# A change to a kernel

A Trainium2 kernel in raw Bass. Each change is traced through the code before it is run; then its result is given, and at the end why.

## The inputs

From the reference program:

~~~python
kernel_name = 'mk_decoder_postln_d4_seqx_r4_c4b520'
~~~

The reference program's inputs, by name, type and shape:

~~~text
x: float32 [8, 256, 256]
ctx_1024: float32 [8, 77, 256]
L0_attn_qkv_w: float32 [256, 768]
L0_attn_qkv_b: float32 [768]
L0_attn_w1_write: float32 [256, 64]
L0_attn_w2_write: float32 [256, 64]
L0_attn_w1_read: float32 [256, 64]
L0_attn_w2_read: float32 [256, 64]
L0_attn_kv_geo_w: float32 [256, 512]
L0_attn_out_w: float32 [256, 256]
L0_attn_out_b: float32 [256]
L0_attn_kv_gate: float32 []
L0_attn_mem_scale: float32 [16]
L0_attn_decay_logits: float32 [16]
L0_xattn_ln1_w: float32 [256]
L0_xattn_ln1_b: float32 [256]
L0_xattn_ln2_w: float32 [256]
L0_xattn_ln2_b: float32 [256]
L0_xattn_Wq: float32 [256, 1024]
L0_xattn_Wkv: float32 [256, 2048]
L0_xattn_Wo: float32 [1024, 256]
L0_ffn_router_w: float32 [256, 8]
L0_ffn_w1: float32 [8, 256, 256]
L0_ffn_w2: float32 [8, 256, 256]
L0_ffn_shared_gate_up: float32 [256, 512]
L0_ffn_shared_down: float32 [256, 256]
L0_ffn_shared_gate_w: float32 [256, 1]
L1_attn_Wq: float32 [256, 256]
L1_attn_bq: float32 [256]
L1_attn_Wk: float32 [256, 256]
L1_attn_bk: float32 [256]
L1_attn_Wv: float32 [256, 256]
L1_attn_bv: float32 [256]
L1_xattn_ln1_g: float32 [256]
L1_xattn_ln1_b: float32 [256]
L1_xattn_ln2_g: float32 [256]
L1_xattn_ln2_b: float32 [256]
L1_xattn_Wq: float32 [256, 1024]
L1_xattn_Wkv: float32 [256, 2048]
L1_xattn_Wo: float32 [1024, 256]
L1_ffn_expert_sel: float32 [16, 256]
L1_ffn_keys: float32 [16, 256, 64]
L1_ffn_values: float32 [16, 64, 256]
L1_ffn_route_scale: float32 [1]
L2_attn_Wq_w: float32 [256, 256]
L2_attn_Wq_b: float32 [256]
L2_attn_Wk_w: float32 [256, 256]
L2_attn_Wk_b: float32 [256]
L2_attn_Wv_w: float32 [256, 256]
L2_attn_Wv_b: float32 [256]
L2_attn_Wo_w: float32 [256, 256]
L2_attn_Wo_b: float32 [256]
L2_xattn_Wq: float32 [256, 256]
L2_xattn_bq: float32 [256]
L2_xattn_Wk: float32 [256, 256]
L2_xattn_bk: float32 [256]
L2_xattn_Wv: float32 [256, 256]
L2_xattn_bv: float32 [256]
L2_xattn_Wp: float32 [256, 256]
L2_xattn_bp: float32 [256]
L2_ffn_rhs: float32 [256, 256]
L3_attn_W_in: float32 [1024, 256]
L3_attn_b_in: float32 [1024]
L3_attn_W_gate: float32 [512, 256]
L3_attn_b_gate: float32 [512]
L3_attn_W_out: float32 [256, 512]
L3_attn_b_out: float32 [256]
L3_attn_A_log: float32 [512, 16]
L3_attn_B_mat: float32 [512, 16]
L3_attn_C_mat: float32 [512, 16]
L3_attn_D_vec: float32 [512]
L3_xattn_Wq: float32 [256, 256]
L3_xattn_bq: float32 [256]
L3_xattn_Wk: float32 [256, 256]
L3_xattn_bk: float32 [256]
L3_xattn_Wv: float32 [256, 256]
L3_xattn_bv: float32 [256]
L3_xattn_Wo: float32 [256, 256]
L3_xattn_bo: float32 [256]
L3_ffn_gate_w: float32 [256, 8]
L3_ffn_w1: float32 [8, 256, 1024]
L3_ffn_w2: float32 [8, 1024, 256]
~~~

## The kernel

This version passes the check below. Parts that the changes do not touch are left out, as marked.

~~~python
from collections import namedtuple
from contextlib import ExitStack
import numpy as np
import concourse.bass as bass
from concourse import mybir
F32 = mybir.dt.float32
BF16 = mybir.dt.bfloat16
I32 = mybir.dt.int32
U32 = mybir.dt.uint32
ALU = mybir.AluOpType
ACT = mybir.ActivationFunctionType
AX = mybir.AxisListType
P = 128
B = 8
T = 256
D = 256
C = D // P
TT = T // P
# ... lines 19 to 23 left out
CTX = 77
EPS = 1e-5
MASKED = -1e30
BANK = 512
W_COLS = 9984
DH16 = D // H
HB = 64
# ... lines 31 to 46 left out
    at, out = 0, {}
# ... lines 48 to 51 left out
CONST = columns([("ident", 128), ("causal", 128), ("causal_t", 128), ("block", 128), ("tri", 128), ("ones", 128),
# ... lines 53 to 58 left out
SCAN = columns([("wx", C * P), ("wd", C * P), ("wg", C * P), ("bx", 1), ("bd", 1), ("bg", 1), ("a_log", 16),
# ... lines 60 to 76 left out
def part(image, table, name, chunks=None):
    at, n = table[name]
    v = image[:, at:at + n]
    return v.rearrange("p (c n) -> p c n", c=chunks) if chunks else v
def tail_dve(nc, S, dve, meanwhile=None):
    for tt in range(TT):
        nc.vector.bn_stats(S.bst[:, tt, :], S.ysb[:, tt, :])
    dve.drain()
    for tt in range(TT):
        last = nc.vector.bn_aggr(S.mv[:, tt, :], S.bst[:, tt, :])
# ... lines 87 to 93 left out
    for tt in range(TT):
        last = nc.vector.tensor_scalar(S.yn[:, tt, :], S.ysb[:, tt, :], S.mv[:, tt, 0:1], S.rstd[:, tt:tt + 1],
                                       ALU.subtract, ALU.mult)
# ... lines 97 to 105 left out
def tail_pool(nc, S, pool, b):
# ... lines 107 to 109 left out
    nc.gpsimd.tensor_copy(S.x_nat[:, bass.ds(b * TT, TT), :], S.yn[:]).then_inc(S.yn_free, 1)
# ... lines 111 to 114 left out
        for tt in range(TT):
# ... lines 116 to 118 left out
def tail_act(nc, S, act, slot, b):
# ... lines 120 to 122 left out
    nc.scalar.activation(S.x_t[:, :, bass.ds(b * T, T)],
                         S.O[:, slot, :].rearrange("p (c t) -> p c t", c=C), ACT.Copy).then_inc(S.o_free[slot], 1)
def pool_residual(nc, S, pool, b, bias=None):
    pool.wait_ge(S.xres_free, 1)
    pool.sem_inc(S.xres_free, -1)
    x = S.x_nat[:, bass.ds(b * TT, TT), :]
    if bias is None:
        nc.gpsimd.tensor_copy(S.xres[:], x).then_inc(S.xres_ready, 1)
    else:
        for tt in range(TT):
            last = nc.gpsimd.tensor_tensor(S.xres[:, tt, :], S.x_nat[:, bass.ds(b * TT + tt, 1), :].rearrange("p a d -> p (a d)"), bias, ALU.add)
        last.then_inc(S.xres_ready, 1)
def dve_output(nc, S, dve, slot, meanwhile=None):
    dve.wait_ge(S.y_full, 1)
    dve.sem_inc(S.y_full, -1)
    dve.wait_ge(S.xres_ready, 1)
    dve.sem_inc(S.xres_ready, -1)
    nc.vector.tensor_tensor(S.ysb[:], S.O[:, slot, :].rearrange("p (t d) -> p t d", t=TT), S.xres[:], ALU.add)\
        .then_inc(S.o_free[slot], 1)
    dve.drain().then_inc(S.xres_free, 1)
    tail_dve(nc, S, dve, meanwhile)
def sync_x(nc, S, sp, b):
    sp.wait_ge(S.xc_free, 1)
    sp.sem_inc(S.xc_free, -1)
    sp.dma_start(S.xc[:, :, 1:1 + T], S.x_t[:, :, bass.ds(b * T, T)]).then_inc(S.xc_ready, 16)
def prefetch(nc, S, sp, k):
    if k < len(PACK):
        n = sum(w for _, w in PACK[k].values())
        sp.dma_start(S.arena[k % 2][:, 0:n], S.packs[k]).then_inc(S.weights_ready[k], 16)
Marks = namedtuple("Marks", "setup pads v_sb v_full k_full k_sb k_dma q_full q_sb q_dma s_full max_done neg_full neg_sb "
                            "neg_dma st_full exp_done pv_full attn_ready y_full yn_ready yt_full xt_done ln_stat "
# ... lines 154 to 160 stand in the diff
def cross16(nc, S, k, scale):
    W, TB, M = S.arena[k % 2], PACK[k], S.marks
    used = sum(n for _, n in TB.values())
    NK = B * CTX
    with ExitStack() as ctx:
        def sb(name, shape, dt=F32):
            return ctx.enter_context(nc.sbuf_tensor(f"{name}_{k}", shape, dt))
        v2 = W[:, used:used + B * H * 32].rearrange("p (b h m) -> p b h m", b=B, h=H)
        k_pad = W[:, used + B * H * 32:used + B * H * 32 + 4 * NK].rearrange("p (c n) -> p c n", c=4)
        prob_t = sb("prob_t", [P, C, 4, 2, T])
# ... lines 171 to 180 left out
        def bank(j):
            return S.R[:, j // 2, j % 2 * BANK:(j % 2 + 1) * BANK]
# ... lines 183 to 205 left out
        def _(pe):
# ... lines 207 to 231 left out
            def scores(b, qt):
                if qt == 0:
# ... lines 234 to 238 left out
                    else:
                        pe.wait_ge(M.exp_done, 2 * (b - 1))
# ... lines 241 to 254 left out
            def scores_t(b, t):
                if t == 0:
# ... lines 257 to 259 left out
                    else:
                        pe.wait_ge(M.exp_done, 2 * b)
                else:
                    pe.wait_ge(M.exp_done, 2 * b + 1)
# ... lines 264 to 269 left out
            def product(b, t):
                pe.wait_ge(M.exp_done, 2 * b + t + 1)
# ... lines 272 to 284 left out
                if t == 1:
                    last.then_inc(M.pv_full, 1)
            def output(b):
                pe.wait_ge(M.attn_ready, b + 1)
                if b >= 1:
                    pe.wait_ge(M.xt_done, b)
                for tt in range(TT):
                    for t in range(C):
                        last = nc.tensor.matmul(S_y[:, tt * D:(tt + 1) * D], attn_t[:, b % 2, t, tt * P:(tt + 1) * P], wo[:, t, :],
                                                start=(t == 0), stop=(t == C - 1))
                last.then_inc(M.y_full, 1)
            def transposed(b):
                pe.wait_ge(M.yn_ready, b + 1)
                for c in range(C):
                    for tt in range(TT):
                        last = nc.tensor.transpose(S_y[:, (c * TT + tt) * P:(c * TT + tt + 1) * P],
                                                   S.x_nat[:, b * TT + tt, c * P:(c + 1) * P], S.ident)
                last.then_inc(M.yt_full, 1)
# ... lines 303 to 339 left out
        def _(act):
            bk = part(W, TB, "bk")
            def queries(b):
                act.wait_ge(M.q_full, b + 1)
                for t in range(C):
                    last = nc.scalar.activation(q_pad[:, b % 3, 2 * t, :], S_q[:, t * T:(t + 1) * T], ACT.Identity,
                                                bias=bq_s[:, t:t + 1], scale=scale)
# ... lines 347 to 354 left out
            def transposed(b):
                act.wait_ge(M.yt_full, b + 1)
                nc.scalar.activation(S.x_t[:, :, b * T:(b + 1) * T], S_y.rearrange("p (c t) -> p c t", c=C), ACT.Copy)\
                    .then_inc(M.xt_done, 1)
# ... lines 359 to 382 left out
        def _(dve):
# ... lines 384 to 396 left out
            def residual(b):
                dve.wait_ge(M.y_full, b + 1)
                dve.wait_ge(M.xres_ready, b + 1)
                nc.vector.tensor_tensor(S.ysb[:], S_y.rearrange("p (t d) -> p t d", t=TT), xres[:, b % 2, :, :], ALU.add)
                dve.drain()
                for tt in range(TT):
                    nc.vector.bn_stats(S.bst[:, tt, :], S.ysb[:, tt, :])
                dve.drain()
                for tt in range(TT):
                    last = nc.vector.bn_aggr(S.mv[:, tt, :], S.bst[:, tt, :])
                last.then_inc(M.ln_stat, 1)
            def normalised(b):
                dve.wait_ge(M.rstd_ready, b + 1)
                for tt in range(TT):
                    last = nc.vector.tensor_scalar(S.x_nat[:, b * TT + tt, :], S.ysb[:, tt, :], S.mv[:, tt, 0:1],
                                                   S.rstd[:, tt:tt + 1], ALU.subtract, ALU.mult)
                last.then_inc(M.yn_ready, 1)
# ... lines 414 to 420 left out
            for pair in range(B // 2):
                dve.wait_ge(M.v_full, pair + 1)
                for s in range(2):
                    heads = S.O[0:CTX, pair % 2, :].rearrange("p (b g m) -> p b g m", b=2, m=32)[:, :, :, 16 * s:16 * s + 16]
                    bias = bv[0:CTX, :].rearrange("p (g m) -> p g m", m=32)[:, :, 16 * s:16 * s + 16]
# ... lines 426 to 446 left out
        def _(pool):
            bo = part(W, TB, "bo")
            def residual(b):
                for tt in range(TT):
                    last = nc.gpsimd.tensor_tensor(xres[:, b % 2, tt, :], S.x_nat[:, b * TT + tt, :], bo, ALU.add)
                last.then_inc(M.xres_ready, 1)
# ... lines 453 to 465 left out
def causal16(nc, S, k, scale):
    W, TB, M = S.arena[k % 2], PACK[k], S.marks
    used = sum(n for _, n in TB.values())
    with ExitStack() as ctx:
        def sb(name, shape, dt=F32):
            return ctx.enter_context(nc.sbuf_tensor(f"{name}_{k}", shape, dt))
# ... lines 472 to 513 left out
        def _(pe):
# ... lines 515 to 540 left out
            def scores(b, f):
# ... lines 542 to 559 left out
                for j in range(4):
                    last = nc.tensor.matmul(bank(j).rearrange("p (m n) -> p m n", m=m)[:, :, n - P:n], S.ident_b,
                                            causal.unsqueeze(1).to_broadcast([P, m, P]), start=False, stop=True,
                                            skip_group_check=True)
# ... lines 564 to 573 left out
            def scores_t(b, f):
# ... lines 575 to 582 left out
                for i, c in enumerate(range(4) if f == 2 else (2 * f, 2 * f + 1)):
                    for j in range(4):
                        nc.tensor.matmul(bank(j)[:, i * n:(i + 1) * n], k_pad[32 * j:32 * j + 17, b % 3, c, kt * P:(kt + 1) * P],
                                         q_pad[32 * j:32 * j + 17, b % 3, c, kt * P:T], start=(i == 0), stop=False,
                                         skip_group_check=True)
                m = BANK // n
                for j in range(4):
                    last = nc.tensor.matmul(bank(j).rearrange("p (m n) -> p m n", m=m)[:, :, 0:P], S.ident_b,
                                            causal_t.unsqueeze(1).to_broadcast([P, m, P]), start=False, stop=True,
                                            skip_group_check=True)
# ... lines 593 to 624 left out
            def transposed(b):
                pe.wait_ge(M.yn_ready, b + 1)
                if b + 4 < B:
                    pe.wait_ge(M.v_sb, b + 5)
                for c in range(C):
                    for tt in range(TT):
                        last = nc.tensor.transpose(S_y[:, (c * TT + tt) * P:(c * TT + tt + 1) * P],
                                                   S.x_nat[:, b * TT + tt, c * P:(c + 1) * P], S.ident)
                last.then_inc(M.yt_full, 1)
# ... lines 634 to 711 left out
            def transposed(b):
                act.wait_ge(M.yt_full, b + 1)
                nc.scalar.activation(S.x_t[:, :, b * T:(b + 1) * T], S_y.rearrange("p (c t) -> p c t", c=C), ACT.Copy)\
                    .then_inc(M.xt_done, 1)
# ... lines 716 to 777 left out
            def normalised(b):
                dve.wait_ge(M.rstd_ready, b + 1)
                for tt in range(TT):
                    last = nc.vector.tensor_scalar(S.x_nat[:, b * TT + tt, :], S.ysb[:, tt, :], S.mv[:, tt, 0:1],
                                                   S.rstd[:, tt:tt + 1], ALU.subtract, ALU.mult)
                last.then_inc(M.yn_ready, 1)
# ... lines 784 to 812 left out
            def residual(b):
                for tt in range(TT):
                    last = nc.gpsimd.tensor_tensor(xres[:, b % 2, tt, :], S.x_nat[:, b * TT + tt, :], bo, ALU.add)
                last.then_inc(M.xres_ready, 1)
# ... lines 817 to 831 left out
    W, TB, M = S.arena[k % 2], PACK[k], S.marks
    used = sum(n for _, n in TB.values())
    with ExitStack() as ctx:
        def sb(name, shape, dt=F32):
            return ctx.enter_context(nc.sbuf_tensor(f"{name}_{k}", shape, dt))
# ... lines 837 to 1052 left out
            def transposed(b):
                act.wait_ge(M.yt_full, b + 1)
                nc.scalar.activation(S.x_t[:, :, b * T:(b + 1) * T], S_y.rearrange("p (c t) -> p c t", c=C), ACT.Copy)\
                    .then_inc(M.xt_done, 1)
# ... lines 1057 to 1116 left out
            def normalised(b):
                dve.wait_ge(M.rstd_ready, b + 1)
                for tt in range(TT):
                    last = nc.vector.tensor_scalar(S.x_nat[:, b * TT + tt, :], S.ysb[:, tt, :], S.mv[:, tt, 0:1],
                                                   S.rstd[:, tt:tt + 1], ALU.subtract, ALU.mult)
                last.then_inc(M.yn_ready, 1)
# ... lines 1123 to 1159 left out
    W, TB, M = S.arena[k % 2], PACK[k], S.marks
    spare = S.arena[(k + 1) % 2]
    used = sum(n for _, n in TB.values())
# ... lines 1163 to 1165 left out
        at = [(i, name) for i in range(-AHEAD, B + 4) for name, of in jobs.items() if 0 <= i + of < B]
# ... lines 1167 to 1171 left out
        def sb(name, shape, dt=F32):
            return ctx.enter_context(nc.sbuf_tensor(f"{name}_{k}", shape, dt))
# ... lines 1174 to 1187 left out
        state = scratch(RT * T).rearrange("p (j t) -> p j t", j=RT)
# ... lines 1189 to 1393 left out
            def output(b):
                pe.wait_ge(M.attn_ready, b + 1)
                mixed_free(b + 3, "out")
                for tt in range(TT):
                    for t in range(C):
                        last = nc.tensor.matmul(S_y[:, tt * D:(tt + 1) * D], attn_t[:, b % 2, t, tt * P:(tt + 1) * P], wo[:, t, :],
                                                start=(t == 0), stop=(t == C - 1))
                last.then_inc(M.yd_full, 1)
            def transposed(b):
                pe.wait_ge(M.yn_ready, b + 1)
                mixed_free(b + 4, "tail")
                for c in range(C):
                    for tt in range(TT):
                        last = nc.tensor.transpose(S_y[:, (c * TT + tt) * P:(c * TT + tt + 1) * P],
                                                   S.x_nat[:, b * TT + tt, c * P:(c + 1) * P], S.ident)
                last.then_inc(M.ya_full, 1)
# ... lines 1410 to 1515 left out
            def transposed(b):
                mixed_full()
                nc.scalar.activation(S.x_t[:, :, b * T:(b + 1) * T], S_y.rearrange("p (c t) -> p c t", c=C), ACT.Copy)\
                    .then_inc(M.yb_done, 1)
# ... lines 1520 to 1629 left out
            def normalised(b):
                dve.wait_ge(M.rstd_ready, b + 1)
                for tt in range(TT):
                    last = nc.vector.tensor_scalar(S.x_nat[:, b * TT + tt, :], S.ysb[:, tt, :], S.mv[:, tt, 0:1],
                                                   S.rstd[:, tt:tt + 1], ALU.subtract, ALU.mult)
                last.then_inc(M.yn_ready, 1)
# ... lines 1636 to 1686 left out
            def residual(b):
                for tt in range(TT):
                    last = nc.gpsimd.tensor_tensor(xres[:, b % 2, tt, :], S.x_nat[:, b * TT + tt, :], bo, ALU.add)
                last.then_inc(M.xres_ready, 1)
# ... lines 1691 to 1722 left out
    W, TB, M = S.arena[k % 2], PACK[k], S.marks
    spare = S.arena[(k + 1) % 2]
    used = sum(n for _, n in TB.values())
# ... lines 1726 to 1741 left out
        at = PERCEIVER_JOBS.index(name)
        return job_at[b, at // 3, at % 3] + 1
    with ExitStack() as ctx:
        def sb(name, shape, dt=F32):
            return ctx.enter_context(nc.sbuf_tensor(f"{name}_{k}", shape, dt))
        q_t = [spare[:, 0:HP * T].rearrange("p (h t) -> p h t", h=HP), sb("q_t", [P, HP, T])[:]]
        at = HP * T
# ... lines 1749 to 1771 left out
        S_o, S_x = S.O[:, 0, :], S.O[:, 1, :]
# ... lines 1773 to 2038 left out
            def normalised(b):
                dve.wait_ge(M.rstd_ready, b + 1)
                for tt in range(TT):
                    last = nc.vector.tensor_scalar(S.x_nat[:, b * TT + tt, :], S.ysb[:, tt, :], S.mv[:, tt, 0:1],
                                                   S.rstd[:, tt:tt + 1], ALU.subtract, ALU.mult)
                last.then_inc(M.yn_ready, 1)
# ... lines 2045 to 2141 left out
    for tt in range(B * TT):
# ... lines 2143 to 2148 left out
    for tt in range(NT):
        nc.vector.max(top[:, tt, :], prob[:, tt, :])
    dve.drain()
    for tt in range(NT):
# ... lines 2153 to 2168 left out
def moe_silu(nc, S, k):
    W, TB = S.arena[k % 2], PACK[k]
    E, FC, NT = 8, 2, B * TT
    with ExitStack() as ctx:
        def sb(name, shape, dt=F32):
            return ctx.enter_context(nc.sbuf_tensor(f"{name}_{k}", shape, dt))
# ... lines 2175 to 2177 left out
        top = sb("top", [P, NT, 8])
# ... lines 2179 to 2191 left out
        def _(pe):
# ... lines 2193 to 2205 left out
            def outputs(src, w, slot):
# ... lines 2207 to 2332 left out
def moe_relu(nc, S, k):
    W, TB = S.arena[k % 2], PACK[k]
    E, EH, CHOSEN, NT = 16, 64, 4, B * TT
    HC = E * EH // P
    with ExitStack() as ctx:
        def sb(name, shape, dt=F32):
            return ctx.enter_context(nc.sbuf_tensor(f"{name}_{k}", shape, dt))
        prob = sb("prob", [P, NT, E])
        top = sb("top", [P, NT, 8])
# ... lines 2342 to 2357 left out
        def _(pe):
# ... lines 2359 to 2372 left out
            def outputs():
# ... lines 2374 to 2423 left out
        def _(dve):
# ... lines 2425 to 2447 left out
            with dve.Fori(0, B) as b:
# ... lines 2449 to 2458 left out
                dve.wait_ge(S.y_full, 1)
                dve.sem_inc(S.y_full, -1)
# ... lines 2461 to 2468 left out
def int8_product(nc, S, k):
    W, TB = S.arena[k % 2], PACK[k]
    with ExitStack() as ctx:
        def sb(name, shape, dt=F32):
            return ctx.enter_context(nc.sbuf_tensor(f"{name}_{k}", shape, dt))
# ... lines 2474 to 2488 left out
        def _(pe):
# ... lines 2490 to 2502 left out
            def product():
# ... lines 2504 to 2517 left out
                last.then_inc(S.y_full, 1)
# ... lines 2519 to 2528 left out
        def _(act):
            act.wait_ge(S.at_full, 1)
            act.sem_inc(S.at_full, -1)
            nc.scalar.activation(rhs_q[:].rearrange("p c n -> p (c n)"), S.O[:, 0, :], ACT.Copy).then_inc(S.o_free[0], 1)
            act.wait_ge(S.at_full, 1)
            act.sem_inc(S.at_full, -1)
            nc.scalar.activation(rhs_scale[:], S.O[:, 1, 0:D], ACT.Copy).then_inc(S.o_free[1], 1)
            act.drain().then_inc(S.setup_act, 1)
            def rows():
                act.wait_ge(S.at_full, 1)
                act.sem_inc(S.at_full, -1)
                nc.scalar.activation(lhs_q[:].rearrange("p c t -> p (c t)"), S.O[:, 0, :], ACT.Copy).then_inc(S.o_free[0], 1)
# ... lines 2541 to 2546 left out
        def _(dve):
            def quantise(out, x, scale, inv):
# ... lines 2549 to 2552 left out
                nc.vector.reciprocal(inv[:], scale[:])
# ... lines 2554 to 2560 left out
            def rows(b):
                quantise(lhs_i, S.x_nat[:, bass.ds(b * TT, TT), :], row_scale, row_inv).then_inc(S.q_full, 1)
            def output(b, meanwhile=None):
                dve.wait_ge(S.y_full, 1)
                dve.sem_inc(S.y_full, -1)
                for tt in range(TT):
                    last = nc.vector.scalar_tensor_tensor(S.ysb[:, tt, :], S.O[:, 0, tt * D:(tt + 1) * D], row_scale[:, tt:tt + 1],
# ... lines 2568 to 2570 left out
                nc.vector.tensor_tensor(S.ysb[:], S.ysb[:], S.x_nat[:, bass.ds(b * TT, TT), :], ALU.add)
# ... lines 2572 to 2575 left out
            for nb in range(C):
                nc.vector.tensor_copy(col_wide[:, nb, :], col_scale[:, nb:nb + 1].to_broadcast([P, P]))
            dve.drain().then_inc(S.setup_dve, 1)
            dve.wait_ge(S.setup_act, 1)
            dve.sem_inc(S.setup_act, -1)
            rows(0)
            with dve.Fori(0, B - 1) as b:
                output(b, lambda: rows(b + 1))
            output(B - 1)
        @block.gpsimd
# ... lines 2586 to 2640 stand in the diff
            prefetch(nc, S, sp, k + 1)
# ... lines 2642 to 2847 stand in the diff
                dve.drain()
                for tt in range(TT):
                    last = nc.vector.bn_aggr(S.mv[:, tt, :], S.bst[:, tt, :])
                last.then_inc(M.ln_stat, 1)
            def normalised(b):
                dve.wait_ge(M.rstd_ready, b + 1)
                for tt in range(TT):
# ... lines 2855 to 2896 stand in the diff
        def _(pool):
            for b in range(B):
                pool.wait_ge(M.ln_stat, b + 1)
                nc.gpsimd.tensor_scalar(S.rstd[:], S.mv[:, :, 1], EPS, None, ALU.add)
                pool.drain()
                nc.gpsimd.tensor_tensor(S.rstd[:], S.rstd[:], part(S.const, CONST, "neg_half")[:, 0:TT], ALU.pow)\
                    .then_inc(M.rstd_ready, 1)
            settle(pool, M.ln_stat, B)
def moe_capacity(nc, S, k, out):
    W, TB = S.arena[k % 2], PACK[k]
# ... lines 2907 to 2913 left out
    with ExitStack() as ctx:
        def sb(name, shape, dt=F32):
            return ctx.enter_context(nc.sbuf_tensor(f"{name}_{k}", shape, dt))
        prob = sb("prob", [P, NT, E3])
        total = sb("total", [P, NT])
        top = sb("top", [P, NT, 8])
# ... lines 2920 to 2931 left out
        to = sb("to", [P, NT], U32)
        back = sb("back", [P, NT], U32)
        gates = sb("gates", [P, NT])
# ... lines 2935 to 2946 left out
        def _(sp):
# ... lines 2948 to 2950 left out
            def rows(e, s):
# ... lines 2952 to 2980 left out
        def _(pe):
            gate = part(W, TB, "gate", C)
            tri, ones = part(S.const, CONST, "tri"), part(S.const, CONST, "ones")
# ... lines 2984 to 3009 left out
            def expert(s, last_one=False):
# ... lines 3011 to 3038 left out
                for t, n in ROWS:
# ... lines 3040 to 3042 left out
                    if t == 1:
                        last.then_inc(S.y_full, 1)
# ... lines 3045 to 3052 left out
        def _(act):
            act.wait_ge(S.max_ready, 1)
            act.sem_inc(S.max_ready, -1)
            nc.scalar.activation(prob[:], prob[:], ACT.Exp).then_inc(S.p_ready, 1)
# ... lines 3057 to 3217 left out
def decoder(nc, dram, layers=range(12)):
    with ExitStack() as ctx:
        S = Shared()
        def sb(name, shape, dt=F32):
            return ctx.enter_context(nc.sbuf_tensor(name, shape, dt))
# ... lines 3223 to 3226 left out
        S.max_ready = sem("max_ready")
        S.p_ready = sem("p_ready")
        S.o_full = sem("o_full")
        S.q_full = sem("q_full")
        S.v_full = sem("v_full")
        S.v_full_act = sem("v_full_act")
        S.h_full = sem("h_full")
        S.h_full_up = sem("h_full_up")
        S.y_full = sem("y_full")
        S.at_full = sem("at_full")
        S.yt_full = sem("yt_full")
        S.ln_stat = sem("ln_stat")
        S.ln_rstd = sem("ln_rstd")
        S.yn_ready_pe = sem("yn_ready_pe")
        S.yn_ready_pool = sem("yn_ready_pool")
        S.yn_free = sem("yn_free")
        S.x_ready = sem("x_ready")
        S.xres_ready = sem("xres_ready")
        S.xres_free = sem("xres_free")
        S.xc_ready = sem("xc_ready")
        S.xc_free = sem("xc_free")
        S.setup_act = sem("setup_act")
        S.setup_dve = sem("setup_dve")
        S.hid_free = sem("hid_free")
        S.h_ready = sem("h_ready")
        S.sg_ready = sem("sg_ready")
        S.sh_ready = sem("sh_ready")
        S.zeros_ready = sem("zeros_ready")
        S.slots_clear = sem("slots_clear")
        S.to_ready = sem("to_ready")
        S.scattered = sem("scattered")
        S.dispatched = sem("dispatched")
        S.combined = sem("combined")
        S.gathered = sems("gathered", 4)
        S.ye_free = sem("ye_free")
        S.ye_ready = sem("ye_ready")
        S.out_stored = sem("out_stored")
        S.r_free = sems("r_free")
        S.t_free = sems("t_free")
        S.o_free = sems("o_free")
        S.ew_ready = sems("ew_ready")
        S.ew_free = sems("ew_free")
        S.xe_ready = sems("xe_ready")
        S.xe_free = sems("xe_free")
        S.ye_stored = sems("ye_stored")
        S.weights_ready = sems("weights_ready", len(PACK))
        S.marks = Marks(*[sem(f"a_{name}") for name in Marks._fields])
        loaded = ctx.enter_context(nc.semaphore("loaded"))
        set_up = ctx.enter_context(nc.semaphore("set_up"))
        S.x_nat = sb("x_nat", [P, B * TT, D])
        S.x_pad = sb("x_t", [P, C, N + 1])
        S.x_t = S.x_pad[:, :, 0:N]
        S.ctx_t = sb("ctx_t", [P, C, B * CTX])
        S.const = sb("const", [P, sum(n for _, n in CONST.values())])
        S.masks = sb("masks", [P, 3, P], BF16)
        ident_b = sb("ident_b", [P, P], BF16)
        S.arena = [sb(f"arena{i}", [P, W_COLS]) for i in range(2)]
        S.xc = sb("xc", [P, C, 1 + T])
        S.xres = sb("xres", [P, TT, D])
        S.ysb = sb("ysb", [P, TT, D])
        S.yn = sb("yn", [P, TT, D])
        S.bst = sb("bst", [P, TT, 6])
        S.mv = sb("mv", [P, TT, 2])
        S.rstd = sb("rstd", [P, TT])
        S.ident = part(S.const, CONST, "ident")
        S.ident_b = ident_b[:]
        S.R = ctx.enter_context(nc.psum_tensor("R", [P, 2, 2 * BANK], F32))
        S.T = ctx.enter_context(nc.psum_tensor("T", [P, 2, BANK], F32))
        S.O = ctx.enter_context(nc.psum_tensor("O", [P, 2, BANK], F32))
        S.packs = [dram[f"pack{i}"] for i in range(len(PACK))]
        S.ctx_dram, S.w1_dram, S.w2_dram = dram["ctx"], dram["w1"], dram["w2"]
        S.xe_dram = nc.dram_tensor("slots_in", (E3 * CAP + N, D), F32, kind="Internal").ap()
        S.ye_dram = nc.dram_tensor("slots_out", (E3 * CAP + 1, D), F32, kind="Internal").ap()
# ... lines 3300 to 3376 left out
    win, wg = np.asarray(i[s + "W_in"]), np.asarray(i[s + "W_gate"])
    b_in, bg = np.asarray(i[s + "b_in"]), np.asarray(i[s + "b_gate"])
    DI = wg.shape[0]
    col = lambda v: np.asarray(v).reshape(-1, 1)
    scan = []
# ... lines 3382 to 3412 left out
    const = cat(np.eye(P), np.where(j <= p, 0, MASKED), np.where(p <= j, 0, MASKED), np.where(p // 64 == j // 64, 0, MASKED),
                (p <= j) * 1.0, np.ones((P, P)), np.maximum(steps, 0), (steps > 0) * 1.0, rep(np.arange(16)),
                np.full((P, 16), -0.5), np.full((P, 64), 0.5), p * 1.0,
                (p // DH16 == np.arange(HT)) * 1.0, (p // LW == np.arange(H)) * 1.0, even * 1.0, ~even * 1.0, sel)
# ... lines 3417 to 3431 left out
~~~

## The check

Each version is built for the chip and then run in the instruction-level simulator with its race detector on. The run must end, and the outputs must be finite and agree with the reference within bounds. A version can fail by a data race, a semaphore race, a deadlock, NaN or inf, wrong values, a read of memory that it has not written, or a refusal by the build. The simulator fills memory that was never written with NaN and refuses most reads of bytes that still belong to an earlier tile.

## Change 1, to the kernel above

~~~diff
--- before.py
+++ after.py
@@ -154,7 +154,7 @@
                             "rstd_ready xres_ready y_read c_in c_stat c_rstd cn_ready cnt_sb first_done x_done xa_full "
                             "xd_full t_full pt_dve pt_act o_full rec_ready rows_ready recb_sb lat_stat lat_rstd lat_ready spare_free qb_done yb_done qa_full qd_full ya_full "
                             "yd_full feat_ready kg_ready line_ready lam_exp "
-                            "setup_bc g_done prod_done state_done state_used diag_done odd_full odd_sb")
+                            "setup_bc g_done prod_done state_done state_used diag_done odd_full odd_sb d_done")
 def settle(engine, mark, total):
     engine.wait_ge(mark, total)
     engine.sem_inc(mark, -total)
@@ -2586,55 +2586,42 @@
         def _(pool):
             with pool.Fori(0, B) as b:
                 tail_pool(nc, S, pool, b)
-SCAN_GROUPS = ((0, BANK), (BANK, 2 * BANK), (3 * BANK, BANK))
 def selective_scan(nc, S, k):
     W, TB, M = S.arena[k % 2], PACK[k], S.marks
     spare = S.arena[(k + 1) % 2]
     used = sum(n for _, n in TB.values())
-    CT, NS, DEEP, HELD, WIDE = 4, 16, 3, 6, 2 * BANK
-    UNITS = [(g, ct) for g in range(len(SCAN_GROUPS)) for ct in range(CT)]
-    STEPS = len(UNITS) * NS
+    CT, NS, DEEP, HELD, PAIR = 4, 16, 6, 10, 2
+    UNITS = B // PAIR * CT
+    STEPS = UNITS * NS
     with ExitStack() as ctx:
         def sb(name, shape, dt=F32):
             return ctx.enter_context(nc.sbuf_tensor(f"{name}_{k}", shape, dt))
-        decay = W[:, used:used + DEEP * WIDE].rearrange("p (s n) -> p s n", s=DEEP)
-        u = W[:, used + DEEP * WIDE:used + (DEEP + 2) * WIDE].rearrange("p (s n) -> p s n", s=2)
-        top = W_COLS - HELD * WIDE
+        decay = W[:, used:used + DEEP * BANK].rearrange("p (s n) -> p s n", s=DEEP)
+        top = W_COLS - HELD * BANK
         state = spare[:, top:W_COLS].rearrange("p (s n) -> p s n", s=HELD)
-        xp = sb("xp", [P, 2, WIDE])
-        odd = sb("odd", [P, WIDE])
-        delta = sb("delta", [P, 2, WIDE])
-        gated = sb("gated", [P, 2, CT, WIDE])
+        delta = sb("delta", [P, 2, BANK])
+        xp = sb("xp", [P, 2, BANK])
+        u = sb("u", [P, 2, BANK])
+        gated = sb("gated", [P, 3, BANK])
+        odd = sb("odd", [P, BANK])
         neg_a = sb("neg_a", [P, CT, NS])
         bc = sb("bc", [P, CT, NS])
+        half_bg = sb("half_bg", [P, CT, 1])
         diag = sb("diag", [P, CT, NS, HB])
         skip = sb("skip", [P, CT, P])
-        ysb = sb("ysb_own", [P, 2, TT, D])
         swap = sb("swap", [P, P])
         halves = sb("halves", [P, HB])
+        ysb = sb("ysb_own", [P, 2, TT, D])
         scan = part(W, TB, "scan", CT)
+        S_d, S_x = S.T[:, 0, :], S.T[:, 1, :]
         def of(name, ct):
             at, n = SCAN[name]
             return scan[:, ct, at:at + n]
-        def matrix(name, ct):
-            return of(name, ct).rearrange("p (c n) -> p c n", c=C)
-        def width(i):
-            return SCAN_GROUPS[UNITS[i][0]][1]
-        def batches(g):
-            at, n = SCAN_GROUPS[g]
-            return range(at // T, (at + n) // T)
-        def step_of(b):
-            for g in range(len(SCAN_GROUPS)):
-                if b in batches(g):
-                    return (g + 1) * CT * NS + 3 + 4 * (b - batches(g)[0])
-        def out_bank(b):
-            return S.T[:, 0, :] if b == B - 1 else S.O[:, 0, :]
-        def turn_bank(b):
-            return S.T[:, 1, :] if b == B - 1 else S.O[:, 1, :]
-        def job_psum(i, name):
-            n = width(i)
-            at = BANK if n == BANK and name == "x" else 0
-            return S.T[:].rearrange("p a n -> p (a n)")[:, at:at + n]
+        def all_of(name):
+            at, n = SCAN[name]
+            return scan[:, :, at:at + n]
+        def sums(i, a):
+            return S.R[:, i % 2, a * BANK:(a + 1) * BANK]
         block = ctx.enter_context(nc.Block())
         @block.sync
         def _(sp):
@@ -2642,206 +2629,195 @@
         @block.tensor
         def _(pe):
             wout = part(W, TB, "wout", CT)
-            jobs = [0]
-            def project(i, name):
-                g, ct = UNITS[i]
-                first, n = SCAN_GROUPS[g]
-                if name == "x" and n == BANK:
-                    if jobs[0] > 1:
-                        pe.wait_ge(M.qb_done, jobs[0] - 1)
-                elif jobs[0]:
-                    pe.wait_ge(M.qb_done, jobs[0])
-                w, psum = matrix("w" + name, ct), job_psum(i, name)
-                for ch in range(n // BANK):
-                    for c in range(C):
-                        last = nc.tensor.matmul(psum[:, ch * BANK:(ch + 1) * BANK], w[:, c, :],
-                                                S.x_t[:, c, first + ch * BANK:first + (ch + 1) * BANK],
-                                                start=(c == 0), stop=(c == C - 1))
-                last.then_inc(M.qa_full, 1)
-                jobs[0] += 1
+            def project(i, name, psum, full):
+                g, ct = i // CT, i % CT
+                w = of(name, ct).rearrange("p (c n) -> p c n", c=C)
+                for c in range(C):
+                    last = nc.tensor.matmul(psum, w[:, c, :], S.x_t[:, c, g * BANK:(g + 1) * BANK], start=(c == 0), stop=(c == C - 1))
+                last.then_inc(full, 1)
+            def deltas(i):
+                if i >= 1:
+                    pe.wait_ge(M.g_done, i)
+                project(i, "wd", S_d, M.qa_full)
+            def gates(i):
+                pe.wait_ge(M.d_done, i + 1)
+                project(i, "wg", S_d, M.qa_full)
+            def inputs(i):
+                if i >= 1:
+                    pe.wait_ge(M.x_done, i)
+                project(i, "wx", S_x, M.qd_full)
             def skipped(i):
-                g, ct = UNITS[i]
-                if i >= 1:
-                    pe.wait_ge(M.prod_done, i)
+                if i >= 2:
+                    pe.wait_ge(M.prod_done, i - 1)
                 pe.wait_ge(M.x_done, i + 1)
-                for ch in range(width(i) // BANK):
-                    nc.tensor.matmul(S.R[:, 0, ch * BANK:(ch + 1) * BANK], skip[:, ct, :],
-                                     xp[:, i % 2, ch * BANK:(ch + 1) * BANK], start=True, stop=False, skip_group_check=True)
+                nc.tensor.matmul(sums(i, 0), skip[:, i % CT, :], xp[:, i % 2, :], start=True, stop=False, skip_group_check=True)
             def summed(i, n):
-                g, ct = UNITS[i]
                 q = i * NS + n
                 if n == 0 and 0 < i < CT:
                     pe.wait_ge(M.diag_done, i)
                 pe.wait_ge(M.state_done, q + 2)
-                for ch in range(width(i) // BANK):
-                    cols = slice(ch * BANK, (ch + 1) * BANK)
-                    for a in range(2):
-                        for h in range(2):
-                            rows, to = slice(h * HB, (h + 1) * HB), (h + a) % 2 * HB
-                            last = nc.tensor.matmul(S.R[to:to + HB, a, cols], diag[rows, ct, n + a, :],
-                                                    state[rows, (q + a) % HELD, cols], start=(a == 1 and n == 0),
-                                                    stop=False, skip_group_check=True)
+                for a in range(2):
+                    for h in range(2):
+                        rows, to = slice(h * HB, (h + 1) * HB), (h + a) % 2 * HB
+                        last = nc.tensor.matmul(sums(i, a)[to:to + HB, :], diag[rows, i % CT, n + a, :], state[rows, (q + a) % HELD, :],
+                                                start=(a == 1 and n == 0), stop=False, skip_group_check=True)
                 last.then_inc(M.state_used, 2)
             def swapped(i):
                 pe.wait_ge(M.odd_sb, i + 1)
-                for ch in range(width(i) // BANK):
-                    cols = slice(ch * BANK, (ch + 1) * BANK)
-                    last = nc.tensor.matmul(S.R[:, 0, cols], swap[:], odd[:, cols], start=False, stop=True, skip_group_check=True)
-                last.then_inc(M.pv_full, 1)
-            def output(b):
-                g = 0 if b in batches(0) else 1 if b in batches(1) else 2
-                at = (b - batches(g)[0]) * T
-                if b == batches(g)[0]:
-                    pe.wait_ge(M.prod_done, CT * (g + 1))
-                if b >= 1:
-                    pe.wait_ge(M.y_read, b if b < B - 1 else b - 1)
-                for tt in range(TT):
-                    y = out_bank(b)[:, tt * D:(tt + 1) * D]
-                    for c in range(CT):
-                        nc.tensor.matmul(y, gated[:, g % 2, c, at + tt * P:at + (tt + 1) * P], wout[:, c, :],
-                                         start=(c == 0), stop=False)
-                    last = nc.tensor.matmul(y, part(S.const, CONST, "ones")[0:1, :], part(W, TB, "bo")[0:1, :],
-                                            start=False, stop=True)
-                last.then_inc(M.y_full, 1)
+                nc.tensor.matmul(sums(i, 0), swap[:], odd[:], start=False, stop=True, skip_group_check=True).then_inc(M.pv_full, 1)
+            def output(i):
+                g, ct = i // CT, i % CT
+                if ct == 0:
+                    if g >= 1:
+                        pe.wait_ge(M.xt_done, PAIR * g)
+                    for s in range(PAIR):
+                        for tt in range(TT):
+                            nc.tensor.matmul(S.O[:, s, tt * D:(tt + 1) * D], part(S.const, CONST, "ones")[0:1, :],
+                                             part(W, TB, "bo")[0:1, :], start=(tt == 0), stop=False, skip_group_check=True)
+                pe.wait_ge(M.prod_done, i + 1)
+                for s in range(PAIR):
+                    for tt in range(TT):
+                        at = s * T + tt * P
+                        last = nc.tensor.matmul(S.O[:, s, tt * D:(tt + 1) * D], gated[:, i % 3, at:at + P], wout[:, ct, :],
+                                                start=False, stop=(ct == CT - 1), skip_group_check=True)
+                    if ct == CT - 1:
+                        last.then_inc(M.y_full, 1)
             def transposed(b):
                 pe.wait_ge(M.yn_ready, b + 1)
-                if 1 <= b < B - 1:
-                    pe.wait_ge(M.xt_done, b)
                 for c in range(C):
                     for tt in range(TT):
-                        last = nc.tensor.transpose(turn_bank(b)[:, (c * TT + tt) * P:(c * TT + tt + 1) * P],
+                        last = nc.tensor.transpose(S.O[:, b % PAIR, (c * TT + tt) * P:(c * TT + tt + 1) * P],
                                                    S.x_nat[:, b * TT + tt, c * P:(c + 1) * P], S.ident)
                 last.then_inc(M.yt_full, 1)
-            outputs = {step_of(b): b for b in range(B - 2)}
-            turns = {step_of(b) + 8: b for b in range(B - 2)}
             pe.wait_ge(S.weights_ready[k], 16)
-            for name in "dxg":
-                project(0, name)
+            deltas(0)
+            inputs(0)
+            gates(0)
             pe.wait_ge(M.setup, 1)
-            for i in range(len(UNITS)):
+            for i in range(UNITS):
+                g, ct = i // CT, i % CT
                 skipped(i)
                 for n in range(0, NS, 2):
                     summed(i, n)
-                    q = i * NS + n + 1
-                    if i + 1 < len(UNITS) and n in (0, 2, 6):
-                        project(i + 1, {0: "d", 2: "x", 6: "g"}[n])
-                    if q in outputs:
-                        output(outputs[q])
-                    if q in turns:
-                        transposed(turns[q])
+                    if n == 0:
+                        if g >= 1 and ct == 1:
+                            transposed(PAIR * g - 1)
+                        if i + 1 < UNITS:
+                            deltas(i + 1)
+                    if n == 2:
+                        if i >= 1:
+                            swapped(i - 1)
+                        if i + 1 < UNITS:
+                            inputs(i + 1)
+                    if n == 6 and i + 1 < UNITS:
+                        gates(i + 1)
+                    if n == 8 and i >= 1:
+                        output(i - 1)
+                    if n == 14 and g >= 1 and ct == 0:
+                        transposed(PAIR * g - 2)
                 pe.drain().then_inc(M.odd_full, 1)
-                swapped(i)
-            output(B - 2)
-            output(B - 1)
+            swapped(UNITS - 1)
+            output(UNITS - 1)
             transposed(B - 2)
             transposed(B - 1)
             settle(pe, M.setup, 1)
-            settle(pe, M.qb_done, jobs[0])
-            settle(pe, M.x_done, len(UNITS))
+            settle(pe, M.d_done, UNITS)
+            settle(pe, M.g_done, UNITS)
+            settle(pe, M.x_done, UNITS)
             settle(pe, M.diag_done, CT - 1)
             settle(pe, M.state_done, STEPS)
-            settle(pe, M.odd_sb, len(UNITS))
-            settle(pe, M.prod_done, len(UNITS))
-            settle(pe, M.y_read, B)
+            settle(pe, M.odd_sb, UNITS)
+            settle(pe, M.prod_done, UNITS)
             settle(pe, M.yn_ready, B)
             settle(pe, M.xt_done, B)
         @block.scalar
         def _(act):
-            jobs = [0]
-            def evacuated(i, name, dst, func):
-                g, ct = UNITS[i]
-                jobs[0] += 1
-                act.wait_ge(M.qa_full, jobs[0])
-                nc.scalar.activation(dst, job_psum(i, name), func, bias=of("b" + name, ct)).then_inc(M.qb_done, 1)
             def deltas(i):
-                evacuated(i, "d", delta[:, i % 2, 0:width(i)], ACT.Relu)
+                act.wait_ge(M.qa_full, 2 * i + 1)
+                nc.scalar.activation(delta[:, i % 2, :], S_d, ACT.Relu, bias=of("bd", i % CT)).then_inc(M.d_done, 1)
             def inputs(i):
-                evacuated(i, "x", xp[:, i % 2, 0:width(i)], ACT.Identity)
-                act.drain().then_inc(M.x_done, 1)
+                act.wait_ge(M.qd_full, i + 1)
+                nc.scalar.activation(xp[:, i % 2, :], S_x, ACT.Identity, bias=of("bx", i % CT)).then_inc(M.x_done, 1)
             def gates(i):
-                g, ct = UNITS[i]
-                evacuated(i, "g", gated[:, g % 2, ct, 0:width(i)], ACT.Sigmoid)
-                act.drain().then_inc(M.g_done, 1)
+                act.wait_ge(M.qa_full, 2 * i + 2)
+                nc.scalar.activation(gated[:, i % 3, :], S_d, ACT.Tanh, bias=half_bg[:, i % CT, :], scale=0.5).then_inc(M.g_done, 1)
             def decays(i, n):
-                g, ct = UNITS[i]
                 q = i * NS + n
                 if q >= DEEP:
                     act.wait_ge(M.state_done, q - DEEP + 1)
-                nb = width(i) // T
-                nc.scalar.activation(decay[:, q % DEEP, 0:width(i)].rearrange("p (b t) -> p b t", b=nb)[:, :, 1:T],
-                                     delta[:, i % 2, 0:width(i)].rearrange("p (b t) -> p b t", b=nb)[:, :, 1:T], ACT.Exp,
-                                     scale=neg_a[:, ct, n:n + 1]).then_inc(M.exp_done, 1)
+                nc.scalar.activation(decay[:, q % DEEP, :].rearrange("p (b t) -> p b t", b=PAIR)[:, :, 1:T],
+                                     delta[:, i % 2, :].rearrange("p (b t) -> p b t", b=PAIR)[:, :, 1:T], ACT.Exp,
+                                     scale=neg_a[:, i % CT, n:n + 1]).then_inc(M.exp_done, 1)
             def diagonal(ct, n):
                 last = nc.scalar.activation(diag[:, ct, n, :], halves[:], ACT.Identity, scale=bc[:, ct, n:n + 1])
                 if n == NS - 1:
                     last.then_inc(M.diag_done, 1)
             def odd_part(i):
                 act.wait_ge(M.odd_full, i + 1)
-                nc.scalar.activation(odd[:, 0:width(i)], S.R[:, 1, 0:width(i)], ACT.Copy).then_inc(M.odd_sb, 1)
+                nc.scalar.activation(odd[:], sums(i, 1), ACT.Copy).then_inc(M.odd_sb, 1)
             def transposed(b):
                 act.wait_ge(M.yt_full, b + 1)
-                nc.scalar.activation(S.x_t[:, :, b * T:(b + 1) * T], turn_bank(b).rearrange("p (c t) -> p c t", c=C), ACT.Copy)\
+                nc.scalar.activation(S.x_t[:, :, b * T:(b + 1) * T], S.O[:, b % PAIR, :].rearrange("p (c t) -> p c t", c=C), ACT.Copy)\
                     .then_inc(M.xt_done, 1)
-            turns = {step_of(b) + 12: b for b in range(B - 2)}
             act.wait_ge(S.weights_ready[k], 16)
-            at, _ = SCAN["a_log"]
-            nc.scalar.activation(neg_a[:], scan[:, :, at:at + NS], ACT.Exp)
+            nc.scalar.activation(neg_a[:], all_of("a_log"), ACT.Exp)
             act.drain()
             nc.scalar.activation(neg_a[:], neg_a[:], ACT.Copy, scale=-1.0)
             deltas(0)
             inputs(0)
             act.wait_ge(M.setup_bc, 1)
-            for i in range(len(UNITS)):
-                g, ct = UNITS[i]
+            for i in range(UNITS):
+                g, ct = i // CT, i % CT
                 for n in range(NS):
                     decays(i, n)
-                    q = i * NS + n
-                    if i == 0 and n == 3:
+                    if i == 0 and n == 4:
                         gates(0)
-                    if i >= 1 and n == 3:
-                        odd_part(i - 1)
-                    if i + 1 < len(UNITS):
+                    if i + 1 < CT:
+                        diagonal(i + 1, n)
+                    if n == 6:
+                        if i >= 1:
+                            odd_part(i - 1)
+                        if g >= 1 and ct == 1:
+                            transposed(PAIR * g - 2)
+                    if n == 8 and g >= 1 and ct == 1:
+                        transposed(PAIR * g - 1)
+                    if i + 1 < UNITS:
                         if n == 9:
                             deltas(i + 1)
-                        if n == 10:
+                        if n == 11:
                             inputs(i + 1)
-                        if n == 13:
+                        if n == 14:
                             gates(i + 1)
-                    if i + 1 < CT:
-                        diagonal(i + 1, n)
-                    if q in turns:
-                        transposed(turns[q])
-            odd_part(len(UNITS) - 1)
+            odd_part(UNITS - 1)
             transposed(B - 2)
             transposed(B - 1)
             settle(act, M.setup_bc, 1)
-            settle(act, M.qa_full, jobs[0])
-            settle(act, M.odd_full, len(UNITS))
+            settle(act, M.qa_full, 2 * UNITS)
+            settle(act, M.qd_full, UNITS)
+            settle(act, M.odd_full, UNITS)
             settle(act, M.yt_full, B)
         @block.vector
         def _(dve):
             def weighted(i):
-                n = width(i)
-                dve.wait_ge(M.qb_done, 3 * i + 2)
-                nc.vector.tensor_tensor(u[:, i % 2, 0:n], xp[:, i % 2, 0:n], delta[:, i % 2, 0:n], ALU.mult)
+                dve.wait_ge(M.d_done, i + 1)
+                dve.wait_ge(M.x_done, i + 1)
+                nc.vector.tensor_tensor(u[:, i % 2, :], xp[:, i % 2, :], delta[:, i % 2, :], ALU.mult)
             def scanned(i, n):
                 q = i * NS + n
                 dve.wait_ge(M.exp_done, q + 1)
                 if q >= HELD:
                     dve.wait_ge(M.state_used, q - HELD + 1)
-                nc.vector.tensor_tensor_scan(state[:, q % HELD, 0:width(i)], decay[:, q % DEEP, 0:width(i)],
-                                             u[:, i % 2, 0:width(i)], 0.0, ALU.mult, ALU.add).then_inc(M.state_done, 1)
+                nc.vector.tensor_tensor_scan(state[:, q % HELD, :], decay[:, q % DEEP, :], u[:, i % 2, :], 0.0, ALU.mult, ALU.add)\
+                    .then_inc(M.state_done, 1)
             def product(i):
-                g, ct = UNITS[i]
-                n = width(i)
                 dve.wait_ge(M.pv_full, i + 1)
                 dve.wait_ge(M.g_done, i + 1)
-                nc.vector.tensor_tensor(gated[:, g % 2, ct, 0:n], gated[:, g % 2, ct, 0:n], S.R[:, 0, 0:n], ALU.mult)\
+                nc.vector.scalar_tensor_tensor(gated[:, i % 3, :], gated[:, i % 3, :], 1.0, sums(i, 0), ALU.add, ALU.mult)\
                     .then_inc(M.prod_done, 1)
             def residual(b):
                 dve.wait_ge(M.y_full, b + 1)
-                nc.vector.tensor_tensor(ysb[:, b % 2, :, :], out_bank(b).rearrange("p (t d) -> p t d", t=TT),
-                                        S.x_nat[:, b * TT:(b + 1) * TT, :], ALU.add).then_inc(M.y_read, 1)
+                nc.vector.tensor_tensor(ysb[:, b % 2, :, :], S.O[:, b % PAIR, :].rearrange("p (t d) -> p t d", t=TT),
+                                        S.x_nat[:, b * TT:(b + 1) * TT, :], ALU.add)
                 dve.drain()
                 for tt in range(TT):
                     nc.vector.bn_stats(S.bst[:, tt, :], ysb[:, b % 2, tt, :])
@@ -2855,42 +2831,43 @@
                     last = nc.vector.tensor_scalar(S.x_nat[:, b * TT + tt, :], ysb[:, b % 2, tt, :], S.mv[:, tt, 0:1],
                                                    S.rstd[:, tt:tt + 1], ALU.subtract, ALU.mult)
                 last.then_inc(M.yn_ready, 1)
-            outputs = {step_of(b) + 5: b for b in range(B - 2)}
-            norms = {step_of(b) + 7: b for b in range(B - 2)}
             dve.wait_ge(S.weights_ready[k], 16)
-            b_at, c_at = SCAN["b"][0], SCAN["c0"][0]
-            nc.vector.tensor_tensor(bc[:], scan[:, :, b_at:b_at + NS], scan[:, :, c_at:c_at + NS], ALU.mult)
+            nc.vector.scalar_tensor_tensor(bc[:], all_of("b"), 0.5, all_of("c0"), ALU.mult, ALU.mult)
+            nc.vector.tensor_scalar(half_bg[:], all_of("bg"), 0.5, None, ALU.mult)
             nc.vector.tensor_tensor(halves[:], S.ident[:, 0:HB], S.ident[:, HB:P], ALU.add)
             dve.drain().then_inc(M.setup_bc, 1)
             nc.vector.memset(decay.rearrange("p s (b t) -> p (s b) t", t=T)[:, :, 0:1], 0.0)
             for ct in range(CT):
-                nc.vector.tensor_scalar(skip[:, ct, :], S.ident, of("d", ct), None, ALU.mult)
+                nc.vector.tensor_scalar(skip[:, ct, :], S.ident, of("d", ct), 0.5, ALU.mult, ALU.mult)
             nc.vector.tensor_copy(swap[:, 0:HB], S.ident[:, HB:P])
             nc.vector.tensor_copy(swap[:, HB:P], S.ident[:, 0:HB])
             nc.vector.tensor_tensor(diag[:, 0, :, :], halves[:].unsqueeze(1).to_broadcast([P, NS, HB]),
                                     bc[:, 0, :].unsqueeze(2).to_broadcast([P, NS, HB]), ALU.mult).then_inc(M.setup, 1)
             weighted(0)
             dve.drain()
-            for i in range(len(UNITS)):
+            for i in range(UNITS):
+                g, ct = i // CT, i % CT
+                leaving = g >= 1 and ct == 0
                 for n in range(NS):
                     scanned(i, n)
-                    q = i * NS + n
-                    if n == 3 and i >= 1:
+                    if n == 6 and i >= 1:
                         product(i - 1)
-                    if n == 11 and i + 1 < len(UNITS):
+                    if n == 8 and i + 1 < UNITS:
                         weighted(i + 1)
-                    if q in outputs:
-                        residual(outputs[q])
-                    if q in norms:
-                        normalised(norms[q])
-            product(len(UNITS) - 1)
+                    if n == 11 and leaving:
+                        residual(PAIR * g - 2)
+                    if n == 13 and leaving:
+                        normalised(PAIR * g - 2)
+                        residual(PAIR * g - 1)
+                    if n == 15 and leaving:
+                        normalised(PAIR * g - 1)
+            product(UNITS - 1)
             for b in (B - 2, B - 1):
                 residual(b)
                 normalised(b)
             settle(dve, M.exp_done, STEPS)
             settle(dve, M.state_used, STEPS)
-            settle(dve, M.pv_full, len(UNITS))
-            settle(dve, M.g_done, len(UNITS))
+            settle(dve, M.pv_full, UNITS)
             settle(dve, M.y_full, B)
             settle(dve, M.rstd_ready, B)
         @block.gpsimd
~~~

### Trace

1. Hunks in order.
   - `Marks` gains `d_done`.
   - `selective_scan` drops `SCAN_GROUPS` for 16 units, each 512 columns wide (two batches). DEEP goes 3→6, HELD 6→10.
   - `u` leaves the arena; `gated` becomes three slots; `half_bg` is new. Sums move to `S.R[:, i % 2, a*BANK...]`, deltas and gates to `S.T[:, 0]`, inputs to `S.T[:, 1]`.
   - PE: new projections and waits, and `output(i)` accumulates per unit into `S.O`. `y_read` and `qb_done` leave this function.
   - ACT: evacuations increment `d_done`, `x_done`, `g_done` directly. Both `act.drain()` calls inside `inputs` and `gates` go. Sigmoid becomes Tanh.
   - DVE: 0.5 factors, a new product, new positions.

2. Space. `decay` shrinks to 6*512 = 3072 floats, against 5*1024 = 5120 for decay plus u before. `state` now starts at 9984-5120 = 4864 where it started at 3840, which leaves the prefetched pack more room. `gated` falls from 8192 floats to 1536. Space closes.

3. Arithmetic. tanh((x+bg)/2)+1 is twice the sigmoid. `bc` and `skip` each carry 0.5, so the product agrees. `half_bg` is written by DVE before the drain that increments `setup_bc`, and ACT waits for that before `gates(0)`. The product takes one PSUM input, which is legal on VectorE.

4. T banks. `deltas(i)` on PE waits `g_done >= i`, after ACT read gates i-1. `gates(i)` waits `d_done >= i+1`, and `inputs(i)` waits `x_done >= i`. First trip: PE `deltas(1)` at i=0, n=0 waits for g_done 1. ACT reaches `gates(0)` at n=4 with no state wait, since q<6, and PE has already issued its gates(0) matmul. No cycle.

5. R banks. Unit 2 reuses slot 0 after `prod_done >= 1`; product(0) follows `pv_full` 1, which follows `odd_sb` 1, so both halves are read. `start=True` for a=1 is given once per half, on separate quadrants; the a=0 bank is opened by `skipped`. The swap matmul of unit i-1 lands in the other slot. Flags are consistent.

6. Could swapped(i-1), placed at n=2, deadlock? It needs `odd_part(i-1)` at ACT n=6, after decays(i,6), which waits state_done 16i+1. Scan (i,0) needs state_used 16i-9, already given. DVE product at n=6 follows scan (i,6), which needs state_used 16i-3; PE finished unit i-1 at 16i. Closed.

7. Group change, i=4. PE output(3) at n=8 gives y_full 1 and 2. DVE residual(0) comes at n=11, normalised(0) at n=13, normalised(1) after scan 15, which needs state_used 70; PE has passed that. PE transposed(0) at n=14 follows summed(4,14), which waits state_done 80. DVE reaches that before normalised(1), and yn_ready 1 is already met. PE transposed(1) is at i=5, n=0. ACT turns both at n=6 and n=8, and PE output(4) at i=5, n=8 waits xt_done 2. ACT decays(5,8) needs state_done 83, reachable. The last pair runs after the loops in matching order.

8. S.O flags. `start=(tt == 0)` clears the whole bank; the second half then finds clear bits and overwrites; each bank holds one batch. The bank is restarted only after xt_done. Fine.

9. Reused SBUF. `gated[i%3]`: gates(i+1) waits a PE matmul issued after output(i-2). `odd`: odd_full i+1 comes after swapped(i-1). `xp`: qd_full i+2 follows skipped(i-1), and weighted(i-1) precedes later state_done counts. `decay`: state_done q-5 covers scan q-6.

10. Does DVE read `u` behind its own write? weighted(i+1) is issued after scan (i,8). decays(i+1,0) waits state_done 16i+11, that is scan (i,10), issued later on the FIFO than weighted. scanned(i+1,0) waits that exp. Ordered. At unit 0 a `dve.drain()` does it.

11. Same question for ACT and `delta`. For unit i+1, `gates(i+1)` at n=14 waits `qa_full` 2i+4. The PE matmul behind it waited `d_done` i+2, raised when deltas(i+1) completed. That round trip orders decays(i+1,0).

12. Unit 0 has no such round trip. ACT issues: Copy into `neg_a` with scale -1; deltas(0) writing `delta[:, 0, :]`; inputs(0); `act.wait_ge(M.setup_bc, 1)`; decays(0,0) reading `delta` and using `neg_a` as pointer scale. gates(0) comes only at n=4. Which wait shows those writes landed? qa_full 1 and qd_full 1 come from PE work that waits only on weights. setup_bc comes from DVE work that also waits only on weights. None follows an ACT completion. The removed `act.drain().then_inc(M.x_done, 1)` in `inputs` stood exactly between these and covered both buffers.

13. Does queue order suffice? The Trainium skill, on the VectorE page's DRAIN section, says a same-engine read after write is not safe without a semaphore, naming a ScalarE accumulator output used as the next `scale`. It also says one intervening op removed the staleness in the DVE measurement, and here inputs(0) lies between deltas(0) and decays(0,0). That is an observation about stale data rather than a recorded ordering. The read follows an unwaited write by two instructions, so a detector that asks for an order finds none.

14. Semaphore endings. PE settles d_done, g_done and x_done after transposed(7), which waits yn_ready 8; DVE's last waits on them precede that. ACT's state_done waits precede odd_sb 16, hence also precede PE's settle. Counts: qa_full 32, qd_full 16, diag_done 3. No leftover. Widths of `b` and `c0` in `SCAN` are left out; no fault can rest on them.

15. Weighing. Deadlock, semaphore counts, banks and values close. The one open place is unit 0 on ACT: `delta[:, 0]` and `neg_a` written, then read by decays(0,0) with no drain or completing wait. It would be met at the first exp, on every schedule. The forecast is a data race, with some doubt because an instruction intervenes.

Verdict before the run: it fails with a data race (chance of passing: 42 in 100).

### Result

The version failed with a data race.

~~~text
RaceCondition: Single-core race (core 0)
READ(delta_9) without proper synchronization with prior op WRITE(delta_9) which is Activation instruction #1598, but this READ is only synchronized with Activation instructions through #1596.
Prior Instruction I-23091 : ACT Activation wait:S[a_qa_full]>=1 out=[dt.float32@delta_9_set:[[1024, 128], [1, 512]]] in=[dt.float32@T_set:[[1024, 128], [1, 512]], dt.float32@arena1_set+2049:[[9984, 128], [1, 1]], 1, 0] func=ActivationFunctionType.Relu  update:S[a_d_done]++1
Current Instruction I-23095 : ACT Activation wait:S[a_setup_bc]>=1 out=[dt.float32@arena1_set+4561:[[9984, 128], [256, 2], [1, 255]]] in=[dt.float32@delta_9_set+1:[[1024, 128], [256, 2], [1, 255]], 0, dt.float32@neg_a_9_set:[[64, 128], [1, 1]], 0] func=ActivationFunctionType.Exp  update:S[a_exp_done]++1
~~~

## Trying a fix

Step 12 found this: deltas(0) is the message's WRITE, #1598, on `delta_9`, and decays(0,0) the READ, covered only through #1596. `neg_a_9`, its pointer scale, has the same gap. One ACT drain after `inputs(0)` supplies both completions; later units have step 11's round trip.

~~~diff
--- before.py
+++ after.py
@@ -2766,4 +2766,5 @@
             deltas(0)
             inputs(0)
+            act.drain()
             act.wait_ge(M.setup_bc, 1)
             for i in range(UNITS):
~~~

The drain follows the Copy into `neg_a`, `deltas(0)` and `inputs(0)`, so the first Exp reads finished data. It changes no semaphore count and no space. It waits only for work whose inputs PE issues without needing decays, so it adds no cycle. The remaining risk is a fault at later units that the first Exp hid; the waits and reused slots traced there close. Chance of passing: 86 in 100.

The patched version passed the check.

The run confirms that the drain closes the reported race, and the check meets no second fault; the patched version was not run on a chip. It cures the fault: the first Exp now follows finished writes. It gives up only the overlap of `inputs(0)` with what follows on ACT. `gates(0)` moved between `act.wait_ge(M.setup_bc, 1)` and the loop would give unit 0 the later units' round trip; that was not run. That `neg_a` needed the drain too was not tested alone.

## Why change 1 failed

Queue order does not make a same-engine read after write safe; some wait or drain between the two has to cover the write's completion. The rule comes from the check and from the Trainium skill's VectorE page. Before the change, the drain in `inputs` supplied this. The skill found for DVE that one intervening op removed the staleness; `inputs(0)` intervenes here, so harm on a chip is unclear.

The trace in hindsight. The forecast was right. Step 12 decided it, by listing ACT's queue for unit 0 apart from the later trips, and step 11 holds for those later units. The failing run settles the doubt in steps 13 and 15: an intervening instruction does not satisfy the detector. It names only the `delta` half of the finding; the `neg_a` half is inferred from the same missing wait, and since one drain covers both, the passing run does not test it apart. The patched version's pass bears out that the waits, banks and counts that the trace closed hold under the check.

To carry over. When a change replaces a drain that carries an increment with an increment on the instruction itself, check every same-engine reader of what came before that drain. Check the first trip apart, since later trips may be ordered by a round trip through another engine that the first lacks.
